# A change to a kernel

A Trainium2 kernel in raw Bass. Each change is traced through the code before it is run; then its result is given, and at the end why.

## The kernel

This version passes the check below. Parts that the changes do not touch are left out, as marked.

~~~python
from contextlib import ExitStack
import numpy as np
import concourse.bass as bass
from concourse import mybir
F32 = mybir.dt.float32
F32R = mybir.dt.float32r
I32 = mybir.dt.int32
I16 = mybir.dt.int16
BF16 = mybir.dt.bfloat16
ALU = mybir.AluOpType
ACT = mybir.ActivationFunctionType
AX = mybir.AxisListType
P = 128
LN_EPS = 1e-5
NORM_EPS = 1e-12
NEVER = -3.0e38
QUAD = 4
LOWEST = -32768
KEY_ROUNDS = 8
PAIR = 2
def passes(a_hi, a_lo, b_hi, b_lo):
    return ((a_hi, b_hi), (a_hi, b_lo), (a_lo, b_hi))
def view(ap):
    return ap.bitcast(F32)
class Shapes:
    def __init__(self, x, tok_w, wq, patterns, process_w, process_v, output_w):
# ... lines 27 to 29 left out
        assert patch_dim == self.chans * self.patch ** 2
        self.rows = self.height // self.patch
        self.cols = self.width // self.patch
        self.tokens = self.rows * self.cols
        self.tile = self.tokens // 2
        self.ptok = PAIR * self.tokens
        self.head = 16
        self.halves = self.dim // P
# ... lines 38 to 46 left out
class Weights:
    def __init__(self, nc, kept, ctx, s):
        def sb(name, shape, dt):
            return ctx.enter_context(nc.sbuf_tensor(name, shape, dt))
        self.ident = kept.enter_context(nc.sbuf_tensor("ident", [P, P], F32))
        self.acts = kept.enter_context(nc.sbuf_tensor("acts", [P, s.images * s.in_tiles], F32))
        self.head_mask = sb("head_mask", [P, P], F32)
        self.bias = sb("bias", [P, s.halves], F32)
        self.tok = [sb(f"tok_w_{x}", [P, s.ksubs, s.dim], F32R) for x in ("hi", "lo")]
        self.qkvu = [sb(f"qkvu_w_{x}", [P, s.halves, 4 * s.dim], F32R) for x in ("hi", "lo")]
        self.wo = [sb(f"wo_w_{x}", [P, s.halves, s.dim], F32R) for x in ("hi", "lo")]
        self.pat = [sb(f"pat_w_{x}", [P, s.halves, s.n_in], F32R) for x in ("hi", "lo")]
class Pixels:
    SLOTS = 6
    QUARTER = 32
    BEFORE = 2
    def __init__(self, nc, ctx, s, x):
        self.s = s
        self.x = x.rearrange("n c (r g i) w -> (n c r) g (i w)", g=4, i=4)
        self.raw = ctx.enter_context(nc.sbuf_tensor("raw", [P, self.SLOTS, 2, 2, s.cols, s.patch], F32))
        self.raw_in = [ctx.enter_context(nc.semaphore(f"raw_in{n}")) for n in range(self.SLOTS)]
        self.pad_in = ctx.enter_context(nc.semaphore("pad_in"))
        assert PAIR * (s.rows + self.BEFORE) == self.QUARTER and s.patch == 4 * P // self.QUARTER
    def slot(self, j, c):
        return j * self.s.chans + c
    def load(self, eng, p, j, c, n):
        s, slot, rows = self.s, self.slot(j, c), self.QUARTER // PAIR
        first = ((p * PAIR + n) * s.chans + c) * s.rows - self.BEFORE
        for g in range(4):
            at = g * self.QUARTER + n * rows
            into = self.raw[at:at + rows, slot].rearrange("r h i w j -> r (h i w j)")
            if isinstance(first, int) and first < 0:
                eng.dma_start(into[0:-first], self.x[0:-first, g]).then_inc(self.pad_in, 16)
                eng.dma_start(into[-first:], self.x[0:first + rows, g]).then_inc(self.raw_in[slot], 16)
            else:
                where = slice(first, first + rows) if isinstance(first, int) else bass.ds(first, rows)
                eng.dma_start(into, self.x[where, g]).then_inc(self.raw_in[slot], 16)
def tower(nc, s, w, loaded_pixels, tok_w, tok_b, pos, mats, patterns, h2_dram):
    with ExitStack() as ctx:
        def sb(name, shape, dt=F32):
            return ctx.enter_context(nc.sbuf_tensor(name, shape, dt))
        def sem(name):
            return ctx.enter_context(nc.semaphore(name))
        T, D, T2 = s.tile, s.dim, s.ptok
        HALF_W = s.cols // 2
        CHANS, QUARTER = s.chans, Pixels.QUARTER
        FFN_BANKS = 4
        FFN = s.in_tiles
        HEADS = D // s.head
# ... lines 96 to 101 left out
        h2 = sb("h2", [T, 2, PAIR, 2, D])
        q_t = sb("q_t", [P, s.halves, T2])
        shared = sb("shared", [P, 4 * PAIR * 2 * D])
        k, v, gate, work = (shared[0:T, n * PAIR * 2 * D:(n + 1) * PAIR * 2 * D].rearrange(
            "p (i t d) -> p i t d", i=PAIR, t=2) for n in range(4))
        TOK_WORDS = s.halves * s.chans * s.patch ** 2
# ... lines 108 to 111 left out
        row_mean = sb("row_mean", [P, 4, s.halves])
        kv = sb("kv", [P, PAIR, s.halves, P])
        g_ts = [sb(f"g_t_{n}", [P, s.halves, T2], F32R) for n in ("hi", "lo")]
        x2_ts = [sb(f"x2_t_{n}", [P, s.halves, T2], F32R) for n in ("hi", "lo")]
# ... lines 116 to 125 left out
        NEWTON_STEPS = 11
        head_scale = sb("head_scale", [T, PAIR, 2 * HEADS])
        gb = [ctx.enter_context(nc.psum_tensor(f"gen{b}", [P, 512], F32)) for b in range(4)]
        fb = [ctx.enter_context(nc.psum_tensor(f"ffn{b}", [P, 512], F32)) for b in range(FFN_BANKS)]
        h2_stored = [sem(f"h2_stored{n}") for n in range(2)]
        tok_in, pat_in, bias_in, bias_made = sem("tok_in"), sem("pat_in"), sem("bias_in"), sem("bias_made")
        mats_in = [sem(f"{n}_in") for n in "qkvuo"]
        consts = sem("consts_made")
        summed, averaged, centred = sem("rows_summed"), sem("rows_averaged"), sem("weights_centred")
        wt_turned, wt_high, wt_low = sem("wt_turned"), sem("wt_high"), sem("wt_low")
        groups = []
        for ks in range(s.ksubs):
            c, half = divmod(ks, 2)
            groups.append(("tok", [tok_nat[:, e, half, c::s.chans] for e in range(s.halves)],
                           [t[:, ks, :] for t in w.tok]))
        for m in range(5):
            for d in range(s.halves):
                dst = w.wo if m == 4 else w.qkvu
                at = 0 if m == 4 else m * D
                groups.append(("mat", [mat_nat[:, m, e, d * P:(d + 1) * P] for e in range(s.halves)],
                               [t[:, d, at:at + D] for t in dst]))
        for d in range(s.halves):
            for g in range(s.in_tiles // 4):
                groups.append(("pat", [pat_nat[:, 4 * g + e, d * P:(d + 1) * P] for e in range(4)],
                               [t[:, d, 4 * g * P:4 * (g + 1) * P] for t in w.pat]))
        TOK_GROUPS = range(s.ksubs)
        MAT_GROUPS = range(s.ksubs, s.ksubs + 5 * s.halves)
        PAT_GROUPS = range(MAT_GROUPS.stop, len(groups))
        tok_done, h_turned = sem("tok_done"), sem("h_turned")
        q_done, kvu_done, kv_done = sem("q_done"), sem("kvu_done"), sem("kv_done")
        heads_done, g_turned, wo_done = sem("heads_done"), sem("g_turned"), sem("wo_done")
        x2_turned, ffn_done = sem("x2_turned"), sem("ffn_done")
        patch_high, h_t_made, h_copied, q_made = sem("patch_high"), sem("h_t_made"), sem("h_copied"), sem("q_made")
        k_made, tanh_made, squares_made = sem("k_made"), sem("tanh_made"), sem("squares_made")
        g_high, x2_high, gelu_done = sem("g_high"), sem("x2_high"), sem("gelu_done")
        pixels_turned, newton_step, scale_made = sem("pixels_turned"), sem("newton_step"), sem("scale_made")
        patch_low, h_low, stats_made, moments_made = sem("patch_low"), sem("h_low"), sem("stats_made"), sem("moments_made")
        v_made, gate_made, kv_masked, head_sq_made = sem("v_made"), sem("gate_made"), sem("kv_masked"), sem("head_sq_made")
        heads_gated, g_made, g_low, h2_made = sem("heads_gated"), sem("g_made"), sem("g_low"), sem("h2_made")
        x2_made, x2_low, sums_kept = sem("x2_made"), sem("x2_low"), sem("sums_kept")
        pool_step, rstd_made, rstd2_made = sem("pool_step"), sem("rstd_made"), sem("rstd2_made")
        def turned_pixels(ks):
            return pixels[:, ks].rearrange("p w (n r) -> p n w r", n=PAIR)[:, :, :, Pixels.BEFORE:]
        def patch_part(part, ks):
            return part[:, ks].rearrange("p (n w r) -> p n w r", n=PAIR, w=s.cols)
        TOK, TURN_H, X2 = (1, 3), (2, 3), (0, 1)
        def tok_cols(img, t):
            at = img * s.tokens + t * T
            return slice(at, at + T)
        def flat(ap):
            return ap.rearrange("p t d -> p (t d)")
        block = ctx.enter_context(nc.Block())
        waited = {e.engine: sem(f"waited_{n}") for n, e in (("pe", nc.tensor), ("dve", nc.vector), ("pool", nc.gpsimd))}
        ORDER = [(step.rstrip("0123456789"), int("0" + step.lstrip("abcdefghijklmnopqrstuvwxyz_")))
                 for step in (
            "kvu0 kvu1 q f0 kvu2 o0 kvu3 f1 kvu4 o1 kvu5 f2 kv o2 f3 f4 heads tok f5 b0 f6 b1 f7 b2 turn_g "
            "f8 b3 f9 wo b4 f10 norm turn_h f11 b5 f12 f13 f14 turn_x f15 keep").split()]
        for kind, count in (("f", FFN), ("o", CHANS), ("b", s.ksubs)):
            assert [n for what, n in ORDER if what == kind] == list(range(count))
        LAST = s.pairs - 1
        def run_pair(steps, i, j, before=True, after=True, later=True):
            for what, n in ORDER:
                if what == "f" and not before and n % 2 == 0 and "pat" in steps:
                    steps["pat"](PAT_GROUPS[n // 2])
                if what not in steps:
                    continue
                if what in ("f", "keep"):
                    if before:
                        steps[what](2 * i + j - 1, (j + 1) % 2, n)
                elif what in "ob":
                    if later:
                        steps[what](2 * i + j + 2, j, n)
                elif what in ("tok", "turn_h"):
                    if j == 0:
                        steps[what](i, 1)
                    elif after:
                        steps[what](i + 1, 0)
                else:
                    steps[what](i, j, n)
        def run_all(eng, steps):
            if "start" in steps:
                steps["start"]()
            for what, n in ORDER:
# ... lines 209 to 220 left out
        def since(eng, semaphore, value):
            if not isinstance(value, int) or value > 0:
                eng.wait_ge(semaphore, value)
        def apart(eng, semaphore, value, other=None, other_value=0):
            if other is not None:
                since(eng, other, other_value)
            eng.wait_ge(semaphore, value)
            eng.sem_inc(waited[eng.engine], 1)
        @block.sync
        def _(sp):
            def load(p, j):
                for c in range(CHANS):
                    sp.wait_ge(pixels_turned, CHANS * (p - 2) + c + 1)
                    for n in range(PAIR):
                        loaded_pixels.load(sp, p, j, c, n)
            def store(i, j):
                p = 2 * i + j
                sp.wait_ge(h2_made, 2 * p + 2)
                for n in range(PAIR):
                    at = p * PAIR + n
                    img = h2_dram[at:at + 1] if isinstance(i, int) else h2_dram[bass.ds(at, 1)]
                    for t in range(2):
                        sp.dma_start(img.rearrange("n (r g w) d -> g w r (n d)", g=2, w=HALF_W)[t],
                                     h2[:, j, n, t]).then_inc(h2_stored[j], 16)
            for e in range(s.halves):
                for h in range(2):
                    rows = tok_w[e * P:(e + 1) * P].rearrange("e (g h x) -> h e g x", h=2, g=4)
                    sp.dma_start(tok_nat[:, e, h].rearrange("p (g x) -> p g x", g=4), rows[h]).then_inc(tok_in, 16)
            for c in range(CHANS):
                loaded_pixels.load(sp, 0, 0, c, 0)
# ... lines 251 to 266 left out
        def _(pe):
            def turn_weights(n):
                kind, src, _ = groups[n]
                m = (n - s.ksubs) // s.halves
                if kind == "tok":
                    pe.wait_ge(tok_in, 16 * 2 * s.halves)
                elif kind == "pat":
                    pe.wait_ge(pat_in, 16)
                elif m < 4:
                    pe.wait_ge(centred, m + 1)
                else:
                    pe.wait_ge(mats_in[m], 16)
                if n >= FFN_BANKS:
# ... lines 280 to 283 left out
            def start():
                pe.wait_ge(consts, 5)
                for n in TOK_GROUPS:
                    turn_weights(n)
                tok(0, 0)
                for n in MAT_GROUPS:
                    turn_weights(n)
                turn_h(0, 0)
            def tok(i, j):
                p = 2 * i + j
                first = isinstance(p, int) and p == 0
                if not first:
                    pe.wait_ge(patch_low, s.ksubs * (p + 1))
                for m in range(s.halves):
                    if m == 0:
                        since(pe, kv_masked, p)
                    else:
                        since(pe, gate_made, 2 * p)
                    n = 0
                    for ks in range(s.ksubs):
                        if first and m == 0:
                            pe.wait_ge(wt_low, ks + 1)
                            pe.wait_ge(patch_low, ks + 1)
                        for a, b in passes(*w.tok, *patch):
                            last = pe.matmul(gb[TOK[m]][:, 0:T2], a[:, ks, m * P:(m + 1) * P], b[:, ks],
                                             start=n == 0, stop=n == 3 * s.ksubs - 1)
                            n += 1
                    last.then_inc(tok_done, 1)
            def turn_h(i, j):
                p = 2 * i + j
                pe.wait_ge(h_t_made, 2 * p + 2)
                for img in range(PAIR):
                    since(pe, h2_made, 2 * p - 1 + img)
                    for t in range(2):
                        for m in range(s.halves):
                            last = pe.transpose(gb[2 + img][0:T, t * D + m * P:t * D + (m + 1) * P],
                                                h_t[:, m, tok_cols(img, t)], w.ident[:])
                    last.then_inc(h_turned, 1)
            def q_proj(i, j, _):
                p = 2 * i + j
                pe.wait_ge(h_low, 2 * p + 2)
                for m in range(s.halves):
                    since(pe, x2_low, 2 * p - 1 + m)
                    n = 0
                    for d in range(s.halves):
                        for a, b in passes(*w.qkvu, *h_ts):
                            last = pe.matmul(gb[m][:, 0:T2], a[:, d, m * P:(m + 1) * P], b[:, d, :],
                                             start=n == 0, stop=n == 3 * s.halves - 1)
                            n += 1
                    last.then_inc(q_done, 1)
            def kvu_proj(i, j, n):
                p = 2 * i + j
                img, mat = divmod(n, 3)
                if n == 0:
                    pe.wait_ge(h_low, 2 * p + 2)
                    if isinstance(p, int) and p == 0:
                        pe.wait_ge(wt_low, MAT_GROUPS.stop)
                bank, reader, value = ((2, h_copied, 2 * p + 1), (3, h_copied, 2 * p + 2), (0, q_made, 2 * p + 1),
                                       (1, q_made, 2 * p + 2), (2, k_made, 2 * p + 1), (3, v_made, 2 * p + 1))[n]
                pe.wait_ge(reader, value)
                at = (1 + mat) * D
                for t in range(2):
                    n = 0
                    for d in range(s.halves):
                        for a, b in passes(*h_ts, *w.qkvu):
                            last = pe.matmul(gb[bank][0:T, t * D:(t + 1) * D], a[:, d, tok_cols(img, t)],
                                             b[:, d, at:at + D], start=n == 0, stop=n == 3 * s.halves - 1)
                            n += 1
                last.then_inc(kvu_done, 1)
            def kv_prod(i, j, _):
                p = 2 * i + j
                pe.wait_ge(k_made, 2 * p + 2)
                pe.wait_ge(v_made, 2 * p + 2)
                for img in range(PAIR):
                    for m in range(s.halves):
                        at = (img * s.halves + m) * P
                        for t in range(2):
                            last = pe.matmul(gb[1][:, at:at + P], k[:, img, t, m * P:(m + 1) * P],
                                             v[:, img, t, m * P:(m + 1) * P], start=t == 0, stop=t == 1)
                last.then_inc(kv_done, 1)
            def heads(i, j, _):
                p = 2 * i + j
                pe.wait_ge(kv_masked, p + 1)
                for img in range(PAIR):
                    if img == 1:
                        pe.wait_ge(gate_made, 2 * p + 1)
                    for t in range(2):
                        for m in range(s.halves):
                            last = pe.matmul(gb[(2, 0)[img]][0:T, t * D + m * P:t * D + (m + 1) * P],
                                             q_t[:, m, tok_cols(img, t)], kv[:, img, m, :], start=True, stop=True)
                    last.then_inc(heads_done, 1)
            def turn_tokens(p, made, turned, banks, free):
                pe.wait_ge(made, 2 * p + 2)
                for m in range(s.halves):
                    if free is not None:
                        pe.wait_ge(free, 2 * p + 3 + m)
                    for img in range(PAIR):
                        for t in range(2):
                            last = pe.transpose(gb[banks[m]][:, tok_cols(img, t)],
                                                work[:, img, t, m * P:(m + 1) * P], w.ident[0:T, 0:T])
                    last.then_inc(turned, 1)
            def turn_g(i, j, _):
                p = 2 * i + j
                is_last = isinstance(p, int) and p == s.pairs - 1
                turn_tokens(p, g_made, g_turned, TOK, None if is_last else h_t_made)
            def wo(i, j, _):
                p = 2 * i + j
                pe.wait_ge(g_low, 2 * p + 2)
                for img in range(PAIR):
                    for t in range(2):
                        n = 0
                        for d in range(s.halves):
                            for a, b in passes(*g_ts, *w.wo):
                                last = pe.matmul(gb[TURN_H[img]][0:T, t * D:(t + 1) * D], a[:, d, tok_cols(img, t)],
                                                 b[:, d, :], start=n == 0, stop=n == 3 * s.halves - 1)
                                n += 1
                    last.then_inc(wo_done, 1)
            def ffn(p, par, f):
                if f == 0:
# ... lines 403 to 413 left out
            run_all(pe, {
                "start": start, "pat": turn_weights,
                "tok": tok, "turn_h": turn_h, "q": q_proj, "kvu": kvu_proj, "kv": kv_prod,
                "heads": heads, "wo": wo, "f": ffn, "turn_g": turn_g,
                "turn_x": lambda i, j, _: turn_tokens(2 * i + j, x2_made, x2_turned, X2, None),
            })
        @block.scalar
        def _(act):
            def weights_high(n):
                _, src, (hi, _) = groups[n]
                act.wait_ge(wt_turned, n + 1)
                act.activation(hi, fb[n % FFN_BANKS][:, 0:P * len(src)], ACT.Copy).then_inc(wt_high, 1)
            def start():
# ... lines 427 to 438 left out
                act.wait_ge(bias_made, 1)
                tok(0, 0)
                for n in MAT_GROUPS:
                    weights_high(n)
                copy_h(0, 0)
            def split_pixels(p, j, ks):
                act.wait_ge(pixels_turned, CHANS * p + ks // 2 + 1)
                if ks == 0:
                    since(act, tok_done, 2 * p)
                act.activation(patch_part(patch[0], ks), turned_pixels(ks), ACT.Copy).then_inc(patch_high, 1)
            def tok(i, j):
                p = 2 * i + j
                since(act, kvu_done, 6 * p)
                for m in range(s.halves):
                    act.wait_ge(tok_done, 2 * p + m + 1)
                    act.activation(h_ts[0][:, m], gb[TOK[m]][:, 0:T2], ACT.Identity, bias=w.bias[:, m:m + 1])
                    act.activation(h_t[:, m], gb[TOK[m]][:, 0:T2], ACT.Identity,
                                   bias=w.bias[:, m:m + 1]).then_inc(h_t_made, 1)
            def copy_h(i, j):
                p = 2 * i + j
                since(act, h2_made, 2 * p)
                for img in range(PAIR):
                    act.wait_ge(h_turned, 2 * p + img + 1)
                    act.activation(flat(h[:, img]), gb[2 + img][0:T, :], ACT.Copy).then_inc(h_copied, 1)
            def q_relu(i, j, _):
                p = 2 * i + j
                since(act, heads_done, 2 * p)
                for m in range(s.halves):
                    act.wait_ge(q_done, 2 * p + m + 1)
                    act.activation(q_t[:, m], gb[m][:, 0:T2], ACT.Relu, scale=s.head ** -0.5).then_inc(q_made, 1)
            def k_relu_or_tanh(i, j, n):
                p = 2 * i + j
                img, mat = divmod(n, 3)
                if mat == 0:
                    since(act, kv_done, p)
                    act.wait_ge(kvu_done, 6 * p + n + 1)
                    act.activation(flat(k[:, img]), gb[(2, 1)[img]][0:T, :], ACT.Relu,
                                   scale=s.head ** -0.5).then_inc(k_made, 1)
                if mat == 2:
                    since(act, g_made, 2 * p)
                    act.wait_ge(rstd_made, p + 1)
                    act.wait_ge(kvu_done, 6 * p + n + 1)
                    for t in range(2):
                        last = act.activation(gate[:, img, t], gb[(0, 3)[img]][0:T, t * D:(t + 1) * D], ACT.Tanh,
                                              scale=rstd_half[:, 2 * img + t:2 * img + t + 1])
                    last.then_inc(tanh_made, 1)
            def squares(i, j, _):
                p = 2 * i + j
                since(act, x2_turned, 2 * p)
                for img in range(PAIR):
                    act.wait_ge(heads_done, 2 * p + img + 1)
                    for t in range(2):
                        last = act.activation(work[:, img, t], gb[(2, 0)[img]][0:T, t * D:(t + 1) * D], ACT.Square,
                                              scale=rstd[:, 0, 2 * img + t:2 * img + t + 1])
                    last.then_inc(squares_made, 1)
            def high(p, turned, used, per, banks, dst, made):
                since(act, used, per * p)
                for m in range(s.halves):
                    act.wait_ge(turned, 2 * p + m + 1)
                    act.activation(dst[:, m], gb[banks[m]][:, 0:T2], ACT.Copy).then_inc(made, 1)
            def gelu(p, par, f):
                if f == 0:
                    since(act, sums_kept, p - 1)
                act.wait_ge(ffn_done, FFN * p + f + 1)
                for img in range(PAIR):
                    cols = fb[f % FFN_BANKS][:, img * s.tokens:(img + 1) * s.tokens]
                    at = img * FFN + f
                    last = act.activation(cols, cols, ACT.Gelu, accum_out=gelu_sum[:, par, at:at + 1])
                last.then_inc(gelu_done, 1)
            run_all(act, {
                "start": start, "pat": weights_high,
                "b": split_pixels, "tok": tok, "turn_h": copy_h, "q": q_relu, "kvu": k_relu_or_tanh,
                "heads": squares, "f": gelu,
                "turn_g": lambda i, j, _: high(2 * i + j, g_turned, wo_done, 2, TOK, g_ts[0], g_high),
                "turn_x": lambda i, j, _: high(2 * i + j, x2_turned, ffn_done, FFN, X2, x2_ts[0], x2_high),
            })
        @block.vector
        def _(dve):
            def weights_low(n):
                _, src, (hi, lo) = groups[n]
                dve.wait_ge(wt_high, n + 1)
                dve.tensor_tensor(lo, fb[n % FFN_BANKS][:, 0:P * len(src)], view(hi), ALU.subtract).then_inc(wt_low, 1)
            def centre(m):
                dve.wait_ge(mats_in[m], 16)
                dve.reduce_sum(row_mean[:, m], mat_nat[:, m], axis=AX.X).then_inc(summed, 1)
                dve.wait_ge(summed, m + 1)
                dve.tensor_scalar(row_mean[:, m], row_mean[:, m], 1.0 / D, None, ALU.mult).then_inc(averaged, 1)
                dve.wait_ge(averaged, m + 1)
                for e in range(s.halves):
                    last = dve.tensor_scalar(mat_nat[:, m, e], mat_nat[:, m, e], row_mean[:, m, e:e + 1], None,
                                             ALU.subtract)
                last.then_inc(centred, 1)
            def start():
# ... lines 532 to 539 left out
                for m in range(4):
                    centre(m)
                tok(0, 0)
                for n in MAT_GROUPS:
                    weights_low(n)
                h_moments(0, 0)
            def turn_pixels(p, j, c):
                slot = loaded_pixels.slot(j, c)
                if isinstance(p, int) and p == 0 and c == 0:
                    dve.wait_ge(pad_in, 16 * 4)
                since(dve, patch_high, s.ksubs * (p - 1) + 2 * c + 2)
                since(dve, patch_low, s.ksubs * (p - 1) + 2 * c + 2)
                dve.wait_ge(raw_in[slot], 16 * 4 * PAIR * (p // 2 + 1) if isinstance(p, int) else 16 * 4 * PAIR // 2 * (p - j + 2))
                for h in range(2):
                    last = dve.transpose(pixels[:, 2 * c + h],
                                         raw[:, slot, h].rearrange("p i w j -> p w i j"))
                last.then_inc(pixels_turned, 1)
            def split_pixels(p, j, ks):
                dve.wait_ge(patch_high, s.ksubs * p + ks + 1)
                dve.tensor_tensor(patch_part(patch[1], ks), turned_pixels(ks), view(patch_part(patch[0], ks)),
                                  ALU.subtract).then_inc(patch_low, 1)
            def tok(i, j):
                p = 2 * i + j
                for m in range(s.halves):
                    dve.wait_ge(h_t_made, 2 * p + m + 1)
                    dve.tensor_tensor(h_ts[1][:, m], h_t[:, m], view(h_ts[0][:, m]), ALU.subtract).then_inc(h_low, 1)
            def aggregate(p, which):
                apart(dve, stats_made, 2 * p + which + 1)
                for t in range(2 * PAIR):
                    last = dve.bn_aggr(moments[:, which, t], stats[:, t])
                last.then_inc(moments_made, 1)
            def h_moments(i, j):
                p = 2 * i + j
                since(dve, rstd_made, p)
                since(dve, moments_made, 2 * p)
                for img in range(PAIR):
                    dve.wait_ge(h_copied, 2 * p + img + 1)
                    for t in range(2):
                        last = dve.bn_stats(stats[:, 2 * img + t], h[:, img, t])
                last.then_inc(stats_made, 1)
                aggregate(p, 0)
            def v_or_gate(i, j, n):
                p = 2 * i + j
                img, mat = divmod(n, 3)
                if mat == 1:
                    since(dve, kv_done, p)
                    dve.wait_ge(rstd_made, p + 1)
                    dve.wait_ge(kvu_done, 6 * p + n + 1)
                    dve.tensor_tensor(v[:, img], gb[(3, 2)[img]][0:T, :].rearrange("p (t d) -> p t d", t=2),
                                      rstd_sq[:, 2 * img:2 * img + 2].unsqueeze(2).to_broadcast([T, 2, D]),
                                      ALU.mult).then_inc(v_made, 1)
                if mat == 2:
                    dve.wait_ge(tanh_made, 2 * p + img + 1)
                    dve.scalar_tensor_tensor(flat(gate[:, img]), flat(gate[:, img]), 1.0, gb[(0, 3)[img]][0:T, :],
                                             ALU.add, ALU.mult).then_inc(gate_made, 1)
            def mask_kv(i, j, _):
                p = 2 * i + j
                since(dve, heads_done, 2 * p)
                if isinstance(p, int) and p == 0:
                    dve.wait_ge(consts, 5)
                dve.wait_ge(kv_done, p + 1)
                n = PAIR * s.halves
                dve.tensor_tensor(kv[:].rearrange("p i m d -> p (i m) d"),
                                  gb[1][:].rearrange("p (n d) -> p n d", n=n),
                                  w.head_mask[:].unsqueeze(1).to_broadcast([P, n, P]), ALU.mult).then_inc(kv_masked, 1)
            def head_scales(p):
                steps = 0
                x, y, xy = (t[:].rearrange("t i h -> t (i h)") for t in (head_sq, head_scale, newton))
                def after(instruction):
                    nonlocal steps
                    steps += 1
                    instruction.then_inc(newton_step, 1)
                    dve.wait_ge(newton_step, NEWTON_STEPS * p + steps)
                dve.wait_ge(head_sq_made, 2 * p + 2)
                after(dve.tensor_scalar(x, x, 1.0 / s.head, NORM_EPS ** 2, ALU.mult, ALU.max))
                after(dve.tensor_scalar(y.bitcast(I32), x.bitcast(I32), -0.5, float(0x5F3759DF), ALU.mult, ALU.add))
                for _ in range(3):
                    after(dve.tensor_tensor(xy, x, y, ALU.mult))
                    after(dve.scalar_tensor_tensor(xy, xy, -0.5, y, ALU.mult, ALU.mult))
                    after(dve.scalar_tensor_tensor(y, xy, 1.5, y, ALU.add, ALU.mult))
                by_tile = head_scale[:].rearrange("t i (g h) -> t (i g) h", g=2)
                dve.tensor_tensor(by_tile, by_tile, rstd_sq_half[:].unsqueeze(2).to_broadcast([T, 2 * PAIR, HEADS]),
                                  ALU.mult).then_inc(scale_made, 1)
                assert steps == NEWTON_STEPS
            def norm_and_gate(i, j, _):
                p = 2 * i + j
                for img in range(PAIR):
                    dve.wait_ge(squares_made, 2 * p + img + 1)
                    dve.tensor_tensor(flat(gate[:, img]), gb[(2, 0)[img]][0:T, :], flat(gate[:, img]),
                                      ALU.mult).then_inc(heads_gated, 1)
                    dve.reduce_sum(head_sq[:, img], work[:, img].rearrange("p t (h d) -> p (t h) d", d=s.head),
                                   axis=AX.X).then_inc(head_sq_made, 1)
                head_scales(p)
                dve.wait_ge(heads_gated, 2 * p + 2)
                dve.wait_ge(scale_made, p + 1)
                for img in range(PAIR):
                    dve.tensor_tensor(work[:, img].rearrange("p t (h d) -> p (t h) d", d=s.head),
                                      gate[:, img].rearrange("p t (h d) -> p (t h) d", d=s.head),
                                      head_scale[:, img].unsqueeze(2).to_broadcast([T, 2 * HEADS, s.head]),
                                      ALU.mult).then_inc(g_made, 1)
            def low(p, high_made, banks, dst, made):
                for m in range(s.halves):
                    dve.wait_ge(high_made, 2 * p + m + 1)
                    dve.tensor_tensor(dst[1][:, m], gb[banks[m]][:, 0:T2], view(dst[0][:, m]),
                                      ALU.subtract).then_inc(made, 1)
            def residual(i, j, _):
                p = 2 * i + j
                since(dve, h2_stored[j], 16 * 2 * PAIR * i)
                since(dve, moments_made, 2 * p + 1)
                for img in range(PAIR):
                    dve.wait_ge(wo_done, 2 * p + img + 1)
                    dve.tensor_tensor(flat(h2[:, j, img]), flat(h[:, img]), gb[TURN_H[img]][0:T, :],
                                      ALU.add).then_inc(h2_made, 1)
                    dve.wait_ge(h2_made, 2 * p + img + 1)
# ... lines 654 to 657 left out
            def normalise(i, j, _):
                p = 2 * i + j
                dve.wait_ge(rstd2_made, p + 1)
                for img in range(PAIR):
                    for t in range(2):
                        g = 2 * img + t
                        last = dve.tensor_scalar(work[:, img, t], h2[:, j, img, t], moments[:, 1, g, 0:1],
                                                 rstd[:, 1, g:g + 1], ALU.subtract, ALU.mult)
                    last.then_inc(x2_made, 1)
            def keep_sums(p, par, _):
                dve.wait_ge(gelu_done, FFN * (p + 1))
                imgs = slice(p * PAIR, (p + 1) * PAIR) if isinstance(p, int) else bass.ds(p * PAIR, PAIR)
                dve.tensor_copy(w.acts[:].rearrange("p (t u b) -> p t u b", u=2, b=s.images)[:, :, :, imgs],
                                gelu_sum[:, par].rearrange("p (b u t) -> p t u b", u=2, b=PAIR)).then_inc(sums_kept, 1)
            run_all(dve, {
                "start": start, "pat": weights_low,
                "o": turn_pixels, "b": split_pixels, "tok": tok, "turn_h": h_moments, "kvu": v_or_gate, "kv": mask_kv,
                "heads": norm_and_gate, "wo": residual, "norm": normalise, "keep": keep_sums,
                "turn_g": lambda i, j, _: low(2 * i + j, g_high, TOK, g_ts, g_low),
                "turn_x": lambda i, j, _: low(2 * i + j, x2_high, X2, x2_ts, x2_low),
            })
        @block.gpsimd
        def _(pool):
            STEPS = 4
# ... lines 682 to 696 left out
            def power(p, which, n):
                pool.tensor_scalar(rstd[:, which], moments[:, which, :, 1], LN_EPS, None,
                                   ALU.add).then_inc(pool_step, 1)
                pool.wait_ge(pool_step, STEPS * p + n)
                return pool.tensor_tensor(rstd[:, which], rstd[:, which], minus_half[:], ALU.pow)
            def rstd_of_h(i, j):
                p = 2 * i + j
                apart(pool, moments_made, 2 * p + 1, squares_made, 2 * p)
                power(p, 0, 2).then_inc(pool_step, 1)
                apart(pool, pool_step, STEPS * p + 3)
                pool.tensor_scalar(rstd_half[:], rstd[:, 0], 0.5, None, ALU.mult)
                pool.tensor_tensor(rstd_sq[:], rstd[:, 0], rstd[:, 0], ALU.mult).then_inc(pool_step, 1)
                apart(pool, pool_step, STEPS * p + 4)
                pool.tensor_scalar(rstd_sq_half[:], rstd_sq[:], 0.5, None, ALU.mult).then_inc(rstd_made, 1)
            def rstd_of_h2(i, j, _):
                p = 2 * i + j
                apart(pool, moments_made, 2 * p + 2, x2_made, 2 * p)
                power(p, 1, 5).then_inc(rstd2_made, 1)
# ... lines 715 to 717 left out
def route(nc, s, w, process_w, process_v, output_w, output_p, search_steps, h2_dram, out):
    with ExitStack() as ctx:
        def sb(name, shape, dt=F32):
            return ctx.enter_context(nc.sbuf_tensor(name, shape, dt))
        def sem(name):
            return ctx.enter_context(nc.semaphore(name))
        B, D = s.images, s.dim
        IN_T, PROC_T, OUT_T = s.in_tiles, s.n_proc // P, s.n_out // P
        assert 2 * B == P and IN_T == OUT_T and s.k_in == s.k_out
        HALF = s.n_in // 2
        HALF_T = IN_T // 2
        ROUNDS = KEY_ROUNDS
        STAGE = 2 * ROUNDS
# ... lines 731 to 739 left out
        NARROW = s.n_proc // 2
# ... lines 741 to 750 left out
        UNROLL = 4
        TOKENS = s.tokens // 2
        CHUNK = 7
        CHUNKS = TOKENS // CHUNK
        EARLY = 4
# ... lines 756 to 761 left out
        def h2_home(g):
            for n, home in enumerate(homes):
                if g < home.shape[1]:
                    return n, g
                g -= home.shape[1]
        peak = sb("peak", [P, 1])
# ... lines 768 to 786 left out
        turn = [ctx.enter_context(nc.psum_tensor(f"rt{b}", [P, 512], F32)) for b in range(3)]
        sums = ctx.enter_context(nc.psum_tensor("sums", [P, 512], F32))
        prod = [ctx.enter_context(nc.psum_tensor(f"rp{b}", [P, 512], F32)) for b in range(4)]
# ... lines 790 to 805 left out
        def half_rows(n):
            return slice(n * B, (n + 1) * B)
        def by_token(ap):
            return ap.rearrange("p (t d) -> p t d", d=D)
        def to_all(ap):
            return ap.unsqueeze(1).to_broadcast([P, CHUNK, D])
        block = ctx.enter_context(nc.Block())
        @block.sync
        def _(sp):
# ... lines 815 to 822 left out
            sp.dma_start(out_pat[:], output_p.rearrange("(t p) d -> p t d", p=P)).then_inc(small_in, 16)
            def rows(dram, g):
                return dram.rearrange("(p t) d -> p (t d)", t=TOKENS)[:, g * CHUNK * D:(g + 1) * CHUNK * D]
            for g in range(CHUNKS):
                n, at = h2_home(g)
                if at == 0 and n == 1:
                    sp.wait_ge(turned, fills)
                if at == 0 and n == 2:
                    sp.wait_ge(product, 1)
                sp.dma_start(homes[n][:, at], rows(h2_dram, g)).then_inc(h2_in[n], 16)
            for g in range(CHUNKS):
                n, at = h2_home(g)
                sp.wait_ge(added, g + 1)
                sp.dma_start(rows(out, g), homes[n][:, at]).then_inc(out_stored[g % 4], 16)
            for n in range(4):
                sp.wait_ge(out_stored[n], 16 * len(range(n, CHUNKS, 4)))
        @block.gpsimd
        def _(pool):
            pool.memset(other_half[:], 0.0).then_inc(masks_made, 1)
            pool.wait_ge(masks_made, 1)
            pool.affine_select(out=other_half[:], in_=other_half[:], compare_op=ALU.not_equal, fill=1.0, base=B,
                               pattern=[[-1, P]], channel_multiplier=1).then_inc(masks_made, 1)
            pool.wait_ge(masks_made, 2)
            pool.tensor_tensor(same_image[:], other_half[:], w.ident[:], ALU.add).then_inc(masks_made, 1)
            pool.wait_ge(masks_made, 3)
            pool.affine_select(out=same_image[:], in_=same_image[:], compare_op=ALU.not_equal, fill=1.0, base=-B,
                               pattern=[[-1, P]], channel_multiplier=1).then_inc(masks_made, 1)
            pool.memset(half_width[:], HALF / 2).then_inc(masks_made, 1)
            pool.memset(values[:, :, s.d_pv:], 1.0).then_inc(masks_made, 1)
        @block.tensor
        def _(pe):
# ... lines 854 to 859 left out
            def turn_table(f):
                r, first = tables[f]
                pe.wait_ge(process_in[r % 2], 16 * (r // 2 + 1))
                if f >= 4:
                    pe.wait_ge(copied, f - 3)
                for e in range(4):
                    last = pe.transpose(prod[f % 4][:, e * P:(e + 1) * P],
                                        process_nat[:, r % 2, (first + e) * P:(first + e + 1) * P], w.ident[:])
                last.then_inc(turned, 1)
            def sum_halves(n):
                pe.wait_ge(counted, n + 1)
                pe.wait_ge(counted_too, n + 1)
                pe.matmul(sums[:, 0:3], same_image[:], count[:], start=True, stop=True).then_inc(summed, 1)
            def place_ties(stage):
                pe.wait_ge(ties_counted, stage)
                pe.matmul(sums[:, 3:4], other_half[:], n_ties[:], start=True, stop=True)
                pe.matmul(sums[:, 4:5], same_image[:], n_sure[:], start=True, stop=True).then_inc(ties_placed, 1)
            def turn_chosen(src, banks, done):
                for n in range(banks):
                    pe.wait_ge(chosen, done + n + 1)
                    for t in range(4 * n, 4 * n + 4):
                        last = pe.transpose(turn[n][:, t % 4 * P:(t % 4 + 1) * P], src[:, t * P:(t + 1) * P], w.ident[:])
                    last.then_inc(chosen_turned, 1)
            def chosen_product(outs, tiles, weights, done):
                half = tiles // 2
                order = sorted(range(tiles), key=lambda t: t % half // 4)
                for n, t in enumerate(order):
                    u, at = divmod(t, half)
                    if n % 8 == 0:
                        pe.wait_ge(chosen_kept, done + n // 8 + 1)
                    for v, out in enumerate(outs):
                        last = pe.matmul(out, chosen_t[:, at * P + u * B:at * P + (u + 1) * B], weights(t, v),
                                         start=n == 0, stop=n == tiles - 1)
                return last
            assert fills == 2 * STAGE
            for n in range(STAGE):
# ... lines 896 to 921 left out
            for n in range(2):
                for u in range(2):
                    at = u * HALF + n * 512
                    last = pe.matmul(prod[n][half_rows(u), :], small_t[:], output_t[:, at:at + 512],
                                     start=True, stop=True)
                last.then_inc(output_product, 1)
            with pe.Fori(0, STAGE // UNROLL) as i:
# ... lines 929 to 946 left out
        def _(act):
# ... lines 948 to 951 left out
            def count_too(n, search):
                act.wait_ge(tried_made, n + search + 1)
                act.activation(reached_too[:], word[:], ACT.Sign, scale=-1.0, bias=tried[:, 4:5],
                               accum_out=signs[:]).then_inc(signs_summed, 1)
                act.wait_ge(signs_summed, n + 1)
                act.activation(count[:, 2:3], signs[:], ACT.Identity, scale=-0.5,
                               bias=half_width[:]).then_inc(counted_too, 1)
            def copy_table(f):
                r, first = tables[f]
                act.wait_ge(turned, f + 1)
                act.activation(process_t[:, first:first + 4, r * P:(r + 1) * P],
                               prod[f % 4][:].rearrange("p (e j) -> p e j", e=4), ACT.Copy).then_inc(copied, 1)
# ... lines 964 to 971 left out
            copy_table(fills - 1)
            def keep_chosen(banks, done):
                for n in range(banks):
                    act.wait_ge(chosen_turned, done + n + 1)
                    act.activation(chosen_t[:, n * 512:(n + 1) * 512], turn[n][:], ACT.Copy).then_inc(chosen_kept, 1)
            keep_chosen(2, 0)
# ... lines 978 to 1005 left out
        def _(dve):
            signalled = {}
            def after(semaphore, instruction):
                signalled[semaphore] = signalled.get(semaphore, 0) + 1
                instruction.then_inc(semaphore, 1)
                dve.wait_ge(semaphore, signalled[semaphore])
            def look_through(search):
                dve.tensor_scalar(tried[:], steps[:, 0:5], float(LOWEST), None, ALU.add).then_inc(tried_made, 1)
                dve.wait_ge(tried_made, search * (ROUNDS + 1) + 1)
                def try_three(search, r):
                    n, at = search * ROUNDS + r, 6 * r
                    for m in range(2):
                        last = dve.tensor_scalar(reached[m], word[:], tried[:, 1 + m:2 + m], 0.0, ALU.is_ge, ALU.add,
                                                 accum_out=count[:, m:m + 1])
                    last.then_inc(counted, 1)
                    nxt = slice(at + 6, at + 11) if isinstance(at, int) else bass.ds(at + 6, 5)
                    dve.tensor_scalar(ahead[:], steps[:, nxt], tried[:, 0:1], None, ALU.add).then_inc(ahead_made, 1)
                    dve.wait_ge(summed, n + 1)
# ... lines 1024 to 1026 left out
                    dve.wait_ge(judged, n + 1)
                    size = slice(at + 5, at + 6) if isinstance(at, int) else bass.ds(at + 5, 1)
                    dve.scalar_tensor_tensor(tried[:], found[:].to_broadcast([P, 5]), steps[:, size], ahead[:],
                                             ALU.mult, ALU.add).then_inc(tried_made, 1)
# ... lines 1031 to 1034 left out
            def count_ties(src, kth, is_tie, number, k):
                places = chosen_t[:, 0:src.shape[1]]
                after(tie_step, dve.tensor_scalar(is_tie, src, kth, 0.0, ALU.is_gt, ALU.add, accum_out=n_sure[:]))
                dve.tensor_scalar(is_tie, src, kth, 0.0, ALU.is_equal, ALU.add,
                                  accum_out=n_ties[:]).then_inc(ties_counted, 1)
                dve.wait_ge(ties_counted, number)
                after(tie_step, dve.tensor_tensor_scan(places, is_tie, is_tie, 0.0, ALU.add, ALU.max))
                dve.wait_ge(ties_placed, number)
                after(tie_step, dve.tensor_scalar(quota[:], sums[:, 4:5], -1.0, float(k), ALU.mult, ALU.add))
                after(tie_step, dve.tensor_tensor(quota[:], quota[:], sums[:, 3:4], ALU.subtract))
            def wide_top_k(stage):
# ... lines 1046 to 1059 left out
                for n in range(2):
                    cols = slice(n * 512, (n + 1) * 512)
                    dve.scalar_tensor_tensor(wide[:, cols], ties[:, cols], tried[:, 0:1], wide[:, cols],
                                             ALU.is_gt, ALU.mult).then_inc(chosen, 1)
# ... lines 1064 to 1067 left out
            for r in range(s.k_proc // 8):
                eight = ranked[:, 8 * r:8 * r + 8]
                if r == s.k_proc // 8 - 1:
                    dve.max(eight, src).then_inc(ranks_found, 1)
                else:
                    after(taken, dve.max(eight, src))
                    after(taken, dve.match_replace(out=left[:], in_to_replace=eight, in_values=src, imm_value=NEVER))
# ... lines 1075 to 1100 left out
def vit_tower_kernel(nc, x, tok_w, tok_b, wq, wk, wv, wu, wo, patterns, process_w, process_v,
                     output_w, output_p, pos, search_steps, out):
    s = Shapes(x, tok_w, wq, patterns, process_w, process_v, output_w)
    h2_dram = nc.dram_tensor("h2_dram", [s.images, s.tokens, s.dim], F32, kind="Internal").ap()
    with ExitStack() as kept:
        with ExitStack() as ctx:
            w = Weights(nc, kept, ctx, s)
            loaded_pixels = Pixels(nc, ctx, s, x)
            tower(nc, s, w, loaded_pixels, tok_w, tok_b, pos, (wq, wk, wv, wu, wo), patterns, h2_dram)
        route(nc, s, w, process_w, process_v, output_w, output_p, search_steps, h2_dram.rearrange("n t d -> (n t) d"),
              out.rearrange("n t d -> (n t) d"))
_INS = ["x", "L0_tok_W", "L0_tok_b", "L0_attn_Wq", "L0_attn_Wk", "L0_attn_Wv", "L0_attn_Wu", "L0_attn_Wo",
        "L0_ffn_input_patterns", "L0_ffn_process_input_weights", "L0_ffn_process_values",
        "L0_ffn_output_input_weights", "L0_ffn_output_patterns"]
def position_table(dim):
    d = dim // 2
    exponent = np.float32(2.0) * np.arange(d, dtype=np.float32) / np.float32(d)
    angle = np.power(10000.0, exponent.astype(np.float64)).astype(np.float32).astype(np.float64)
    return np.stack([np.sin(angle), np.cos(angle)], axis=1).reshape(-1).astype(np.float32)
def search_steps():
    size = 4.0 ** np.arange(KEY_ROUNDS - 1, -1, -1)
    rounds = np.stack([0 * size, size, 2 * size, 3 * size, 3 * size - 0.5, size], axis=1)
    return np.tile(np.append(rounds.reshape(-1), np.zeros(6)), (P, 1)).astype(np.float32)
def kernel(**inputs):
# ... lines 1125 to 1130 left out
    for name in _INS:
        a = _np.ascontiguousarray(inputs[name])
        arrays[f"in_{name}_dram"] = a
        args.append(nc.dram_tensor(f"in_{name}_dram", a.shape, _mybir.dt.from_np(a.dtype), kind="ExternalInput").ap())
    dim = inputs["L0_tok_W"].shape[0]
    arrays["position_dram"] = position_table(dim)
    args.append(nc.dram_tensor("position_dram", (dim,), F32, kind="ExternalInput").ap())
    arrays["search_steps_dram"] = search_steps()
    args.append(nc.dram_tensor("search_steps_dram", (P, (KEY_ROUNDS + 1) * 6), F32, kind="ExternalInput").ap())
    n, _, height, width = inputs["x"].shape
    shape = (n, (height // 16) * (width // 16), dim)
    args.append(nc.dram_tensor("out_dram", shape, F32, kind="ExternalOutput").ap())
# ... lines 1143 to 1146 left out
~~~

## The check

Each version is built for the chip and then run in the instruction-level simulator with its race detector on. The run must end, and the outputs must be finite and agree with the reference within bounds. A version can fail by a data race, a semaphore race, a deadlock, NaN or inf, wrong values, a read of memory that it has not written, or a refusal by the build. The simulator fills memory that was never written with NaN and refuses most reads of bytes that still belong to an earlier tile.

## Change 1, to the kernel above

~~~diff
--- before.py
+++ after.py
@@ -168,6 +168,7 @@
             return pixels[:, ks].rearrange("p w (n r) -> p n w r", n=PAIR)[:, :, :, Pixels.BEFORE:]
         def patch_part(part, ks):
             return part[:, ks].rearrange("p (n w r) -> p n w r", n=PAIR, w=s.cols)
+        ROWS = P // 2
         TOK, TURN_H, X2 = (1, 3), (2, 3), (0, 1)
         def tok_cols(img, t):
             at = img * s.tokens + t * T
@@ -178,7 +179,7 @@
         waited = {e.engine: sem(f"waited_{n}") for n, e in (("pe", nc.tensor), ("dve", nc.vector), ("pool", nc.gpsimd))}
         ORDER = [(step.rstrip("0123456789"), int("0" + step.lstrip("abcdefghijklmnopqrstuvwxyz_")))
                  for step in (
-            "kvu0 kvu1 q f0 kvu2 o0 kvu3 f1 kvu4 o1 kvu5 f2 kv o2 f3 f4 heads tok f5 b0 f6 b1 f7 b2 turn_g "
+            "kvu0 kvu1 q f0 kvu2 o0 kvu3 f1 kvu4 o1 kvu5 f2 kv o2 f3 heads0 f4 heads1 tok f5 b0 f6 b1 f7 b2 turn_g "
             "f8 b3 f9 wo b4 f10 norm turn_h f11 b5 f12 f13 f14 turn_x f15 keep").split()]
         for kind, count in (("f", FFN), ("o", CHANS), ("b", s.ksubs)):
             assert [n for what, n in ORDER if what == kind] == list(range(count))
@@ -361,17 +362,23 @@
                             last = pe.matmul(gb[1][:, at:at + P], k[:, img, t, m * P:(m + 1) * P],
                                              v[:, img, t, m * P:(m + 1) * P], start=t == 0, stop=t == 1)
                 last.then_inc(kv_done, 1)
-            def heads(i, j, _):
-                p = 2 * i + j
-                pe.wait_ge(kv_masked, p + 1)
-                for img in range(PAIR):
-                    if img == 1:
-                        pe.wait_ge(gate_made, 2 * p + 1)
-                    for t in range(2):
-                        for m in range(s.halves):
-                            last = pe.matmul(gb[(2, 0)[img]][0:T, t * D + m * P:t * D + (m + 1) * P],
-                                             q_t[:, m, tok_cols(img, t)], kv[:, img, m, :], start=True, stop=True)
-                    last.then_inc(heads_done, 1)
+            def heads(i, j, n):
+                p = 2 * i + j
+                if n == 0:
+                    pe.wait_ge(kv_masked, p + 1)
+                    pe.wait_ge(gate_made, 2 * p + 1)
+                done = {}
+                for t in range(2):
+                    for m in range(s.halves):
+                        for img in range(PAIR):
+                            u = img if n == 0 else 1 - img
+                            at = t * D + m * P + u * ROWS
+                            rows = slice(u * ROWS, (u + 1) * ROWS)
+                            done[img] = pe.matmul(gb[(2, 0)[img]][0:T, at:at + ROWS], q_t[rows, m, tok_cols(img, t)],
+                                                  kv[rows, img, m, u * ROWS:(u + 1) * ROWS], start=True, stop=True)
+                if n == 1:
+                    for img in range(PAIR):
+                        done[img].then_inc(heads_done, 1)
             def turn_tokens(p, made, turned, banks, free):
                 pe.wait_ge(made, 2 * p + 2)
                 for m in range(s.halves):
@@ -482,8 +489,10 @@
                         last = act.activation(gate[:, img, t], gb[(0, 3)[img]][0:T, t * D:(t + 1) * D], ACT.Tanh,
                                               scale=rstd_half[:, 2 * img + t:2 * img + t + 1])
                     last.then_inc(tanh_made, 1)
-            def squares(i, j, _):
-                p = 2 * i + j
+            def squares(i, j, n):
+                p = 2 * i + j
+                if n == 0:
+                    return
                 since(act, x2_turned, 2 * p)
                 for img in range(PAIR):
                     act.wait_ge(heads_done, 2 * p + img + 1)
@@ -621,8 +630,10 @@
                 dve.tensor_tensor(by_tile, by_tile, rstd_sq_half[:].unsqueeze(2).to_broadcast([T, 2 * PAIR, HEADS]),
                                   ALU.mult).then_inc(scale_made, 1)
                 assert steps == NEWTON_STEPS
-            def norm_and_gate(i, j, _):
-                p = 2 * i + j
+            def norm_and_gate(i, j, n):
+                p = 2 * i + j
+                if n == 0:
+                    return
                 for img in range(PAIR):
                     dve.wait_ge(squares_made, 2 * p + img + 1)
                     dve.tensor_tensor(flat(gate[:, img]), gb[(2, 0)[img]][0:T, :], flat(gate[:, img]),
~~~

### Trace

1. The hunks in order.
- Hunk 1 adds `ROWS = P // 2` = 64.
- Hunk 2 turns `f3 f4 heads tok` in `ORDER` into `f3 heads0 f4 heads1 tok`; every engine with a "heads" step is now called twice, n = 0 and n = 1.
- Hunk 3 rewrites PE `heads`: 64-row by 64-column matmuls into `gb[2]` (img 0) and `gb[0]` (img 1), reading `q_t` and `kv`; waits `kv_masked` and `gate_made` move to n = 0; `heads_done` increments move to n = 1.
- Hunk 4 makes ACT `squares` return at n = 0.
- Hunk 5 makes DVE `norm_and_gate` return at n = 0.

2. Parsing and shapes. "heads0" gives ("heads", 0) through `rstrip` of digits and `int("0" + "0")`; "heads1" gives ("heads", 1). The asserts count only f, o and b, which are unchanged. Both fall to `steps[what](i, j, n)` in `run_pair`. Shapes: `gb[2 + img][0:T, :]` of 512 columns is copied to `flat(h[:, img])` of 2·D, so D = 256 and halves = 2. `PAIR * (s.rows + 2) == 32` gives rows = 14. With a square image there are 196 tokens and T = 98; the width line is left out. The Pool step table and most of `run_all` and `ffn` are left out as well.

3. Is every column written, and with the right value? `at = t*256 + m*128 + u*64`. At n = 0, img 0 has u = 0 and writes `gb[2]` columns 0:64, 128:192, 256:320, 384:448. Img 1 has u = 1 and writes `gb[0]` columns 64:128, 192:256, 320:384, 448:512. At n = 1 the roles swap and the other four blocks of each bank are filled, so all 512 columns are written once. The old product contracted 128 rows of `kv`, which `mask_kv` multiplies by `head_mask`. With `self.head = 16` the heads fall into 16-wide blocks, and 64 is a multiple of 16. The lines that fill `head_mask` are left out; for a per-head block mask, rows outside u·64:(u+1)·64 are zero in those columns and the dropped terms contribute nothing.

4. Do the PSUM flags damage earlier blocks? Each matmul has `start=True, stop=True`. The Trainium skill, "PSUM — Partial Sum Buffer", states that the first-matmul flag clears the written bits of the bank but leaves the data, and that unwritten bytes stay readable. Nothing accumulates here, so the n = 0 blocks survive the n = 1 matmuls.

5. Operand legality. `q_t[rows, ...]` and `kv[rows, ...]` both start at partition u·64, that is 0 or 64, an allowed tile start, and both span 64 partitions. The output starts at partition 0 with 98 partitions and 64 fp32 columns. All are F32 as before. The operands are legal.

6. Two row tiles and one bank. The same PSUM page warns that TensorE writes from different row tiles into one bank at the same time collide and need software ordering. Within one call, `gb[2]` sees only u = img-0's tile and `gb[0]` only the other, so neighbours of different tiles go to different banks. Across calls, each bank switches tile: `gb[2]` gets rows 0:64 at n = 0 and rows 64:128 at n = 1. What separates them? No semaphore on the n = 0 matmuls; only step `f4`, run under `if before:`. For a middle pair, the `ffn` matmuls into an `fb` bank stand between, contracting over the 128 partitions of `x2_ts`. The Trainium skill, "TensorE: Matmul & The Clock Gate", states that matmuls start and end in program order and that overlap comes from distinct row groups; a full-array matmul shares rows with both tiles, which plausibly separates them.

7. The first pair. With `before` false, `ffn` is skipped, but `what == "f" and not before and n % 2 == 0 and "pat" in steps` holds for f4, so `turn_weights(PAT_GROUPS[2])` runs: 128-row transposes into `fb`. A full-row instruction stands between heads0 and heads1 here too, which explains the choice of an even f. In the last pair `before` stays true as far as `run_pair` shows. This remains the place with ordering by intervening instructions only, not by semaphore.

8. Waits on the banks before the n = 0 writes. `gb[2]` was last written by kvu4 and read by DVE `v_or_gate` (img 1, mat 1, increments `v_made`); `kv_prod` waits `v_made >= 2p + 2` earlier on PE, which covers it. `gb[0]` was written by kvu2, read by ACT tanh and then by the DVE gate, which increments `gate_made` to 2p + 1; heads0 waits for that. `q` also used `gb[0]`, closed by kvu2's `q_made` wait. The n = 1 matmuls follow the same waits in the PE stream. `kv` is covered by `kv_masked >= p + 1`, and `q_t` by `q_made >= 2p + 2` at kvu3.

9. Can the earlier `gate_made` wait deadlock? For p = 0 it needs 1, from DVE kvu2, which precedes DVE `kv` in `ORDER`; `kv_masked >= 1` already implies that DVE passed it. PE heads0 now precedes f4, so `kv_masked` must not depend on f4. DVE reaches `kv` after kvu5 and the o0, o1 and even-f pat steps before it, all before f4. ACT's f4 `gelu` waits `ffn_done` after heads0, and heads0 needs nothing from ACT at f4 or later. No cycle forms.

10. `heads_done` counts. At n = 1, `done[0]` is the (t 1, m 1, img 0) matmul and `done[1]` the one after it; values 2p + 1 and 2p + 2, two per pair as before: 1, 2 for p = 0, 3, 4 for p = 1. ACT `squares` waits 2p + 1 and reads `gb[2]`; all its writes were issued no later than `done[0]` and matmuls complete in order. The one matmul still running writes `gb[0]`, another bank. Do two tiles running together make the increments ambiguous? Completion in program order keeps 2p + 1 tied to img 0. Readers of the overwrite side, `since(act, heads_done, 2 * p)` in `q_relu` and `since(dve, heads_done, 2 * p)` in `mask_kv`, wait for the previous pair's `done[1]`, the last reader of `q_t` and `kv`.

11. Hunks 4 and 5. The early returns keep `squares_made`, `heads_gated`, `head_sq_made`, `newton_step` and `g_made` at one set of increments per pair, and their position relative to f4 and `tok` is the old one. PE `tok` after heads1 uses banks 1 and 3 with its own waits.

12. Weighing. Coverage, values, waits and counts all close. The riskiest new access is the n = 1 write from the other row tile into `gb[2]` and `gb[0]` with no semaphore after the n = 0 writes. It is closed by `heads0 f4 heads1` in `ORDER`, with the `"pat"` line supplying full-row transposes on the first pair. If that separation does not count as ordering, the failure would be a bank conflict; otherwise the forecast is a pass.

Verdict before the run: it passes the check (chance of passing: 66 in 100).

### Result

The version failed with a data race.

~~~text
PsumBankConflict: PSUM bank conflict (core 0): PE WRITE(gen2) and the earlier PE WRITE(gen2) both use PSUM bank 2, partitions 0-31, and nothing orders them: the earlier instruction is PE instruction #183 and engine PE is only synchronized with PE instructions through #176. PSUM collision: two Tensor Engine matmuls from different row tiles (stationary operands at SBUF partitions 0 and 64, tiling mode 64x128) write the same PSUM bank quadrant (partitions 0-97 and 0-97) without ordering. The PE array runs different row tiles of one tiling mode concurrently; on trn2 this is NRT error 1004 (PSUM_COLLISION) at 4 or more fp32 columns per matmul and silently wrong sums at 1-2 columns.
Prior Instruction I-831 :  PE Matmult out=[dt.float32@gen2_set+384:[[512, 98], [1, 64]]] in=[dt.float32@kv_set+128:[[512, 64], [1, 64]], dt.float32@q_t_set+490:[[784, 64], [1, 98]]] start_tensor_calc=True stop_tensor_calc=True tile_size=(64, 128) tile_position=(0, 0) 
Current Instruction I-839 :  PE Matmult out=[dt.float32@gen2_set+64:[[512, 98], [1, 64]]] in=[dt.float32@kv_set+32832:[[512, 64], [1, 64]], dt.float32@q_t_set+50176:[[784, 64], [1, 98]]] start_tensor_calc=True stop_tensor_calc=True tile_size=(64, 128) tile_position=(64, 0) 
~~~

## Trying a fix

Step 12 of the trace names this risk. In `gen2`, the prior write at +384 is heads0's last block (tile row 0); the current write at +64 is heads1's first (tile row 64). PE is synchronized only through #176, before #183, so `f4` orders nothing. `heads1` must wait for `heads0` to complete.

~~~diff
--- before.py
+++ after.py
@@ -155,4 +155,5 @@
         q_done, kvu_done, kv_done = sem("q_done"), sem("kvu_done"), sem("kv_done")
         heads_done, g_turned, wo_done = sem("heads_done"), sem("g_turned"), sem("wo_done")
+        heads_halved = sem("heads_halved")
         x2_turned, ffn_done = sem("x2_turned"), sem("ffn_done")
         patch_high, h_t_made, h_copied, q_made = sem("patch_high"), sem("h_t_made"), sem("h_copied"), sem("q_made")
@@ -368,4 +369,6 @@
                     pe.wait_ge(kv_masked, p + 1)
                     pe.wait_ge(gate_made, 2 * p + 1)
+                else:
+                    pe.wait_ge(heads_halved, 2 * p + 2)
                 done = {}
                 for t in range(2):
@@ -377,7 +380,6 @@
                             done[img] = pe.matmul(gb[(2, 0)[img]][0:T, at:at + ROWS], q_t[rows, m, tok_cols(img, t)],
                                                   kv[rows, img, m, u * ROWS:(u + 1) * ROWS], start=True, stop=True)
-                if n == 1:
-                    for img in range(PAIR):
-                        done[img].then_inc(heads_done, 1)
+                for img in range(PAIR):
+                    done[img].then_inc(heads_done if n == 1 else heads_halved, 1)
             def turn_tokens(p, made, turned, banks, free):
                 pe.wait_ge(made, 2 * p + 2)
~~~

Each `heads0` call adds two to `heads_halved`, one on the last matmul into each bank, and `heads1` waits for 2 * p + 2, so both `gb[2]` and `gb[0]` change row tile only after completion. The next pair's increments follow that wait on PE, so no early count or deadlock arises. The `heads_done` counts stay the same. Remaining risks are one more semaphore, the left-out mask lines and the adjacent `heads_done` increments from different row tiles. Chance of passing: 86 in 100.

The patched version passed the check.

The run confirms that `heads_halved`, counted on both banks' last `heads0` matmuls and awaited at `heads1`, supplies the missing order; the patched version was not run on a chip. The patch cures the fault and keeps the split and the `f4` placement. It gives up any overlap of `heads1` with the end of `heads0`. The printed lines show no other place to mend.

## Why change 1 failed

The Trainium skill, "PSUM — Partial Sum Buffer", gives the rule that decides the case: different row tiles must not access one PSUM bank at the same time, and software has to synchronise them. Before the change, each `heads` product used one 128-row tile, for which queue order was enough. Overlap on a chip means error 1004; whether the `f4` instructions in between would prevent it was not run.

The trace in hindsight. Step 6 found the pair and noted "No semaphore on the n = 0 matmuls", then excused it: "a full-array matmul shares rows with both tiles, which plausibly separates them". Step 12 wrote that guess as a fact, "It is closed by `heads0 f4 heads1` in `ORDER`", although its last sentence kept a bank conflict as the alternative. The assumption was that an instruction issued in between counts as synchronisation. The page cited in step 6 asks software to order row tiles, and program-order start and end does not say that an earlier matmul has finished before a later one starts.

The `heads` of change 1 showed the gap: waits only under `if n == 0:`, increments only under `if n == 1:`. Step 6 also described the `ffn` matmuls as "contracting over the 128 partitions of `x2_ts`", although those lines are left out, so the closure for a middle pair rested on unseen code. By a count of PE instructions that rests in part on left-out lines, the reported conflict is likely in the first pair. There step 7 gave the transposes of `turn_weights(PAT_GROUPS[2])` the same part: they do stand in between, but the check does not take them as ordering.

When a change splits a matmul into row tiles, list for each PSUM bank and quadrant which row tiles write it, and at every switch between row tiles of one tiling mode look for an explicit PE drain or a PE wait that follows the completion of the earlier writes, for example on their own increment or on that of an engine that waited for them. Matmuls or transposes merely issued in between do not count as that ordering.
